# A change to a kernel

A Trainium2 kernel in raw Bass. Each change is traced through the code before it is run; then its result is given, and at the end why.

## The inputs

From the reference program:

~~~python
kernel_name = 'mk_conv_preact_d2_conv_nchw384_r2_e15f68'
~~~

The reference program's inputs, by name, type and shape:

~~~text
x: float32 [16, 192, 32, 32]
L0_conv_in_proj_w: float32 [844, 192]
L0_conv_conv_w: float32 [448, 1, 3, 3]
L0_conv_conv_b: float32 [448]
L0_conv_dt_bias: float32 [12]
L0_conv_A_log: float32 [12]
L0_conv_D: float32 [12]
L0_conv_norm_w: float32 [384]
L0_conv_norm_b: float32 [384]
L0_conv_out_proj_w: float32 [192, 384]
L1_conv_W_proj: float32 [416, 192]
L1_conv_b_proj: float32 [416]
L1_conv_A_log: float32 [192, 16]
L1_conv_D: float32 [192]
L1_conv_dt_bias: float32 [192]
L1_conv_W_out: float32 [192, 192]
L1_conv_b_out: float32 [192]
~~~

## The kernel

This version passes the check below. Parts that the changes do not touch are left out, as marked.

~~~python
from contextlib import ExitStack
import concourse.bass as bass
from concourse import mybir
ALU = mybir.AluOpType
ACT = mybir.ActivationFunctionType
F32 = mybir.dt.float32
BF16 = mybir.dt.bfloat16
AX_X = mybir.AxisListType.X
P = 128
B, C, H, W = 16, 192, 32, 32
L = H * W
Q = 128
NCH = L // Q
CB_ = C - P
GROUP = 6
GEPS = 1e-5
LEPS = 1e-5
DI = 384
NS = 32
NH = 12
HD = 32
# ... lines 22 to 28 stand in the diff
S1 = 16
PROJ1 = 2 * C + 2 * S1
BLK = 32
SG = P // BLK
NG = S1 // SG
NB = C // BLK
WB = P // BLK
HALF = L // 2
CPH = HALF // Q
# ... lines 38 to 50 stand in the diff
TAPW = 6
IML = (H + 2) * PW + 1
IMB = (H // 2 + 2) * PW + 1
STAGE = IML + 2
BSTAGE = IMB + 2
# ... lines 56 to 62 left out
COL_DB, COL_D, COL_BC = C, 2 * P, 2 * C
WCOLS = 2 * C + 2 * S1
PIECE = (0, 2)
# ... lines 66 to 68 left out
BIAS = {"dA": 0, "xdB": 1, "xA": 2, "BC": 3}
# ... lines 70 to 73 left out
SLOTS_DU, DRING, WRING, HRING, CRING = 4, 3, 2, 3, 6
# ... lines 75 to 100 left out
        self.sem, self.per_image = sem, per_image
    def at(self, n, k):
        return n * self.per_image + k
# ... lines 104 to 110 left out
def build(nc, scratch, x_d, inw_d, cw_d, cb_d, dtb_d, alog0_d, d0_d, nw_d, nb_d, outw_d,
          wp_d, bp_d, alog1_d, d1_d, dtb1_d, wo_d, bo_d, out_d):
    with ExitStack() as ctx:
        def sb(name, shape, dt=F32):
            return ctx.enter_context(nc.sbuf_tensor(name, shape, dt))
        def sem(name):
            return ctx.enter_context(nc.semaphore(name))
        def sig(name, per_image):
            return Signal(sem(name), per_image)
        bank = [ctx.enter_context(nc.psum_tensor(f"bank{i}", [P, 512], F32)) for i in range(8)]
        B_GATE, B_OUT, B_YSUM = 0, 1, 2
# ... lines 122 to 128 stand in the diff
        identb = sb("identb", [P, P], BF16)
        upper = sb("upper", [P, P])
        ones = sb("ones", [P, P])
        maskneg = sb("maskneg", [P, P], BF16)
        sel = sb("sel", [P, BLK])
        ga = sb("ga", [P, 43 * GROUP])
# ... lines 135 to 142 stand in the diff
        wo1a = sb("wo1a", [P, C])
        wo1b = sb("wo1b", [P, C])
        diag1a = sb("diag1a", [P, P])
        diag1b = sb("diag1b", [P, P])
# ... lines 147 to 153 stand in the diff
        nwc = sb("nwc", [P, XM])
        nbc = sb("nbc", [P, XM])
        aneg1 = sb("aneg1", [P, NG * NB])
        d1c = sb("d1c", [P, 2])
# ... lines 158 to 160 left out
        xb = sb("xb", [P, HALF])
        xna = sb("xna", [P, L])
        xnb = sb("xnb", [P, HALF])
        st = sb("st", [P, 2, 2, 6])
        mv = sb("mv", [P, 2, 2])
        spare = sb("spare", [P, 1])
        gm = sb("gm", [P, 2])
        gd = sb("gd", [P, 2])
        gq = sb("gq", [P, 2])
# ... lines 170 to 176 stand in the diff
        dtx = sb("dtx", [P, NCH, NH])
        dte = sb("dte", [P, NCH, NH])
        dtl = sb("dtl", [P, NCH, NH])
        dtu = sb("dtu", [P, NCH, NH])
        dt0 = sb("dt0", [P, NCH, NH])
        da0 = sb("da0", [P, NCH, NH])
        csum = sb("csum", [P, 2, NCH, NH])
        lndt = dtl
        ncs = sb("ncs", [P, NCH, NH])
        cexp = sb("cexp", [P, 2, NCH, NH])
        wend = sb("wend", [P, NCH, NH])
        state = sb("state", [P, DI])
# ... lines 189 to 192 left out
        ssd = sb("ssd", [P, 2 * NH * Q + 2 * (DI + P) + 4 * 2 * DI])
        at = [0]
# ... lines 195 to 197 left out
        att = part(2 * NH * Q).rearrange("p (a h q) -> p a h q", a=2, q=Q)
        xtok = part(2 * (DI + P)).rearrange("p (a d) -> p a d", a=2)
        xw = part(2 * DI).rearrange("p (a d) -> p a d", a=2)
        yint = part(2 * DI).rearrange("p (a d) -> p a d", a=2)
        y0 = part(2 * DI).rearrange("p (a d) -> p a d", a=2)
        yzt = part(2 * DI).rearrange("p (a m q) -> p a m q", a=2, q=Q)
        im = [ssd[:, o:o + 2 * IML].rearrange("p (k d) -> p k d", d=IML) for o in (6 * HALF, 0)]
        imb = ssd[:, 6 * HALF + 2 * IML:6 * HALF + 2 * IML + 2 * IMB].rearrange("p (k d) -> p k d", d=IMB)
        x1a = [sb(f"x1a{p}", [P, L]) for p in range(2)]
        x1b = [sb(f"x1b{p}", [P, HALF]) for p in range(2)]
        xcm = sb("xcm", [P, 3, HALF])
        bcrep = sb("bcrep", [P, NG, 2, HALF])
        delta = sb("delta", [P, 3, HALF])
        u1 = sb("u1", [P, 3, HALF])
        durep = sb("durep", [P, SLOTS_DU, 2, HALF])
        dec = sb("dec", [P, DRING, HALF])
        def decay_of(i):
            return dec[:, DECAY_HOME[i] - 8, :] if DECAY_HOME[i] >= 8 else bank[DECAY_HOME[i]][:, :]
        wr = sb("wr", [P, WRING, HALF])
        bcm = ssd[0:2 * S1, 12 * HALF:14 * HALF].rearrange("p (h t) -> p h t", h=2)
        kept = scratch.rearrange("a w c l -> a (w c l)").rearrange("a (h c k t) -> a h c k t", h=2, c=C, k=2)
        bc_d = nc.dram_tensor("bc_rows", (2, S1, 2, HALF), F32, kind="Internal").ap()
        hst = sb("hst", [P, HRING, HALF])
        carry = sb("carry", [P, HU])
        hc = sb("hc", [P, CRING, HALF])
        cwr = hc[:, 0, 0:8 * 9].rearrange("p (b t) -> p b t", t=9)
        eye = hc[:, 1, 0:BLK]
        y1a = sb("y1a", [P, HALF])
        y1b = sb("y1b", [P, HALF])
        attv = ssd[:, 0:2 * NH * Q]
        sp_e = attv[:, 0:3 * HALF].rearrange("p (c d) -> p c d", d=HALF)
        sp_l = attv[:, 3 * HALF:6 * HALF].rearrange("p (c d) -> p c d", d=HALF)
# ... lines 230 to 238 left out
        gdev_ready = sig("gdev_ready", 2)
        gvar_ps = sig("gvar_ps", 2)
        gve_ready = sig("gve_ready", 2)
        grstd_ready = sig("grstd_ready", 2)
# ... lines 243 to 248 stand in the diff
        dtx_ready = sig("dtx_ready", 1)
        dte_ready = sig("dte_ready", 1)
        dtl_ready = sig("dtl_ready", 1)
        da_ready = sig("da_ready", 1)
# ... lines 253 to 313 left out
        def bc(ap, shape):
            return ap.to_broadcast(shape)
        def chunk_at(s, stage):
            c, odd = divmod(s - SSD_AT - stage, 2)
# ... lines 318 to 328 left out
        nat0 = attv[:, 0:7 * C].rearrange("p (r c) -> p r c", c=C)
        nato = attv[:, 7 * C:11 * C].rearrange("p (r c) -> p r c", c=DI)
        natp = attv[:, 11 * C:15 * C].rearrange("p (r c) -> p r c", c=C)
        natw = y0[:, 0, :].rearrange("p (r c) -> p r c", c=C)
# ... lines 333 to 347 stand in the diff
            for m in range(XM):
                jobs.append((nato[0:n, r, m * P:(m + 1) * P], n, P, [(wo0[:, m, r * P:r * P + n], 0, n)]))
        for r in range(4):
            n = min(P, PROJ1 - r * P)
            for c0, kn, dst in ((0, P, wt1a), (P, CB_, wt1b)):
# ... lines 353 to 359 left out
                outs = [(dst[k0:k0 + kn, d:d + w], s, w) for d, s, w in cols for k0 in ((0,) if kn == P else (0, CB_))]
                jobs.append((natp[0:n, r, c0:c0 + kn], n, kn, outs))
        for r in range(2):
            n = P if r == 0 else CB_
            for c0, kn, dst in ((0, P, wo1a), (P, CB_, wo1b)):
                outs = [(dst[k0:k0 + kn, r * P:r * P + n], 0, n) for k0 in ((0,) if kn == P else (0, CB_))]
                jobs.append((natw[0:n, r, c0:c0 + kn], n, kn, outs))
        copies = []
        total = 0
        for j in jobs:
            total += len(j[3])
            copies.append(total)
        @block.sync
        def _(sp):
            n = [0]
            def load(dst, src):
                sp.dma_start(dst, src, allow_slow_non_contiguous=True).then_inc(s_wload, 16)
                n[0] += 1
            def load_x(k):
                sp.dma_start(xa[:, :], x_d[k, 0:P, :]).then_inc(x_loaded.sem, 16)
                for h in range(2):
                    sp.dma_start(xb[h * CB_:(h + 1) * CB_, :], x_d[k, P:C, h * HALF:(h + 1) * HALF]).then_inc(x_loaded.sem, 16)
            load_x(0)
            load(nat0[:, 0:6, :], inw_d[0:6 * P, :].rearrange("(r p) c -> p r c", p=P))
            load(nat0[0:PROJ0 - 6 * P, 6, :], inw_d[6 * P:PROJ0, :])
            load(nato[:, 0, :], outw_d[0:P, :])
            load(nato[0:CB_, 1, :], outw_d[P:C, :])
            load(natp[:, 0:3, :], wp_d[0:3 * P, :].rearrange("(r p) c -> p r c", p=P))
            load(natp[0:PROJ1 - 3 * P, 3, :], wp_d[3 * P:PROJ1, :])
            load(natw[:, 0, :], wo_d[0:P, :])
            load(natw[0:CB_, 1, :], wo_d[P:C, :])
            for r in range(4):
                q, rows = r // 2, slice(r * BLK, (r + 1) * BLK)
                taps = cw_d.rearrange("(b c) t -> c b t", c=BLK)
                for k in range(2):
                    load(cwr[rows, k:2 * XM:2, :], taps[:, 2 * q + k:4 * XM:4, :])
                load(cwr[rows, 2 * XM:2 * XM + 2, :], taps[:, 4 * XM:4 * XM + 2, :])
            for q in range(2):
                load(cbx[(1 - q) * CB_:(2 - q) * CB_, :], cb_d[0:DI].rearrange("(m p) -> p m", p=P)[q * CB_:(q + 1) * CB_, :])
# ... lines 399 to 405 stand in the diff
            load(nwc[:, :], nw_d.rearrange("(m p) -> p m", p=P))
            load(nbc[:, :], nb_d.rearrange("(m p) -> p m", p=P))
            for k in range(NB):
                for g in range(NG):
                    load(aneg1[:, g * NB + k:g * NB + k + 1], alog1_d[k * BLK:(k + 1) * BLK, g * SG:(g + 1) * SG])
            load(d1c[:, 0:1], d1_d[0:P].rearrange("(p a) -> p a", a=1))
            for h in range(2):
                load(d1c[h * CB_:(h + 1) * CB_, 1:2], d1_d[P:C].rearrange("(p a) -> p a", a=1))
            sp.wait_ge(s_const, 1)
            load(boc[:, 0:1], bo_d[0:P].rearrange("(p a) -> p a", a=1))
            def column(dst, src):
                load(dst, src.rearrange("(p a) -> p a", a=1))
# ... lines 418 to 427 left out
            def keep(par, which, src, piece, done):
                if piece == MID:
                    for h in range(2):
                        sp.dma_start(kept[par, h, P:C, which, :],
                                     src[h * CB_:(h + 1) * CB_, MID, :]).then_inc(done.sem, 16)
                else:
                    h = piece // 2
                    sp.dma_start(kept[par, h, 0:P, which, :], src[:, piece, :]).then_inc(done.sem, 16)
# ... lines 436 to 438 left out
            def read_block(j, par):
                hf, k = divmod(j, NB)
                src = kept[par, hf, k * BLK:(k + 1) * BLK, :, :].rearrange("d k t -> d (k t)").unsqueeze(1)
                dst = durep[:, j % SLOTS_DU, :, :].rearrange("p k t -> p (k t)")
                sp.dma_start(dst, bc(src, [BLK, SG, 2 * HALF])).then_inc(du_read[j % SLOTS_DU].sem, 16)
            def read_rows(hf, g):
                src = bc_d[hf, SG * g:SG * (g + 1), :, :].rearrange("n w t -> n (w t)").unsqueeze(0)
                dst = bcrep[:, g, :, :].rearrange("p w t -> p (w t)")
                sp.dma_start(dst, bc(src, [BLK, SG, 2 * HALF])).then_inc(bc_read[g].sem, 16)
# ... lines 448 to 480 left out
            def shifted_copies(n, u, scan):
                m = CONV_ORDER[u]
                sp.wait_ge(fill_copied.sem, fill_copied.at(n, IM_FILLS[u]))
                if m == 1 and scan:
# ... lines 485 to 495 stand in the diff
                    if end and s == OUT_AT:
                        sp.wait_ge(out_ready.sem, out_ready.at(b - 1, 4))
                        sp.dma_start(out_d[b - 1, 0:P, :], x1a[1 - par][:, :]).then_inc(stored.sem, 16)
                        for h in range(2):
                            sp.dma_start(out_d[b - 1, P:C, h * HALF:(h + 1) * HALF],
# ... lines 501 to 515 left out
                    if first:
                        for u, at in enumerate(IM_AT):
# ... lines 518 to 538 left out
        def _(pool):
            done = [0]
            def made_before(ins):
                done[0] += 1
                ins.then_inc(s_pool, 1)
                pool.wait_ge(s_pool, done[0])
# ... lines 545 to 550 stand in the diff
                made_before(nc.gpsimd.memset(t[:, :], 0.0))
            made_before(nc.gpsimd.memset(gb[CB_:P, :], 0.0))
            for t in (upper, ones, ga, gb[0:CB_, :]):
                made_before(nc.gpsimd.memset(t[:, :], 1.0))
            made_before(nc.gpsimd.memset(neghalf[:, :], -0.5))
# ... lines 556 to 562 stand in the diff
                made_before(nc.gpsimd.affine_select(out=t[:, :], in_=t[:, :], compare_op=ALU.not_equal, fill=1.0,
                                                    base=0, pattern=[[-1, P]], channel_multiplier=1))
            made_before(nc.gpsimd.affine_select(out=upper[:, :], in_=upper[:, :], compare_op=ALU.is_ge, fill=0.0,
                                                base=0, pattern=[[1, P]], channel_multiplier=-1))
            made_before(nc.gpsimd.affine_select(out=maskneg[:, :], in_=maskneg[:, :], compare_op=ALU.is_ge,
                                                fill=MASKED, base=0, pattern=[[1, P]], channel_multiplier=-1))
            for t, off in ((ga[:, :], 0), (gb[0:CB_, :], P)):
                v = t.rearrange("p (q r) -> p q r", r=GROUP)
                made_before(nc.gpsimd.affine_select(out=v, in_=v, compare_op=ALU.is_ge, fill=0.0, base=off,
                                                    pattern=[[-GROUP, 43], [0, GROUP]], channel_multiplier=1))
                made_before(nc.gpsimd.affine_select(out=v, in_=v, compare_op=ALU.is_ge, fill=0.0,
# ... lines 574 to 581 left out
            def scaled_x(n, c):
# ... lines 583 to 587 left out
                nc.gpsimd.tensor_tensor(xw[:, c % 2, :].rearrange("p (h d) -> p h d", d=HD),
                                        xtok[:, c % 2, 0:DI].rearrange("p (h d) -> p h d", d=HD),
                                        bc(wend[:, c, :].unsqueeze(2), [P, NH, HD]), ALU.mult).then_inc(xw_ready.sem, 1)
# ... lines 591 to 621 left out
            def run(b, par, scan, end, first, more):
                for s in range(SLOTS if scan or first else 2):
# ... lines 624 to 626 left out
                    elif scan:
# ... lines 628 to 637 left out
        def _(act):
            nc.scalar.preload_act_table_set(EXP_LN)
            act.wait_ge(s_const, 2)
            for j, (_, n, kn, outs) in enumerate(jobs):
                act.wait_ge(s_wps, j + 1)
                for dst, s, w in outs:
                    src = bank[j % 8][0:kn, s:s + w]
                    nc.scalar.copy(dst, src).then_inc(s_wev, 1)
# ... lines 646 to 648 left out
            nc.scalar.copy(ga[:, P + CB_:2 * P], ga[:, P:P + CB_]).then_inc(s_wev, 1)
            nc.scalar.copy(gb[0:CB_, P + CB_:2 * P], gb[0:CB_, P:P + CB_]).then_inc(s_wev, 1)
            act.wait_ge(s_wev, copies[-1] + 4)
            nc.scalar.copy(gb[CB_:P, 0:2 * P], gb[0:CB_, 0:2 * P]).then_inc(s_wev, 1)
            act.wait_ge(s_prep, PREPS)
            def staged(t, r0):
                return t[:, r0 * PW + 1:r0 * PW + 1 + 16 * PW].rearrange("p (r w) -> p r w", w=PW)[:, :, 0:W]
            def copy_conv(n, u):
                m = CONV_ORDER[u]
                act.wait_ge(conv_ps.sem, conv_ps.at(n, u + 1))
                for h in range(2):
                    t = slice(h * HALF, (h + 1) * HALF)
                    for q in range(2):
                        if m < XM:
                            r, r0 = slice(q * 64, q * 64 + 64), slice(h * 64, h * 64 + 64)
                            bias = cb if q == h else cbx
                            ins = nc.scalar.activation(xs[m][r, t], bank[CONV_BANKS[u][q]][r0, :], ACT.Silu, bias=bias[r0, m:m + 1])
                        else:
                            for j in range(2):
                                r = slice(64 * j + NS * q, 64 * j + NS * (q + 1))
                                t = slice(h * HALF + j * HALF // 2, h * HALF + (j + 1) * HALF // 2)
                                ins = nc.scalar.activation((bs, cs_)[q][0:NS, t], bank[CONV_BANKS[u][h]][r, 0:HALF // 2],
                                                           ACT.Silu, bias=cb[r, XM:XM + 1])
                    ins.then_inc(conv_done.sem, 1)
                nc.scalar.preload_act_table_set(EXP_LN)
# ... lines 674 to 692 stand in the diff
                if r == 0 and c == 0:
                    act.wait_ge(ncs_ready.sem, ncs_ready.at(n, 1))
                if r == 0 and c >= 2:
                    act.wait_ge(y_ps.sem, y_ps.at(n, c - 1))
                for k in range(HPB):
                    h = HPB * r + k
                    ins = nc.scalar.activation(att[:, c % 2, h, :], bank[ROW_BANKS[r]][:, k * Q:(k + 1) * Q], ACT.Exp,
                                               bias=ncs[:, c, h:h + 1])
                ins.then_inc(row_exp.sem, 1)
            def first_block(n, s, step, par, last, again):
# ... lines 703 to 708 stand in the diff
                    nc.scalar.activation(dte[:, :, :], dte[:, :, :], ACT.Exp, scale=-1.0).then_inc(dte_ready.sem, 1)
                    act.wait_ge(dte_ready.sem, dte_ready.at(n, 1))
                    nc.scalar.activation(dtl[:, :, :], dte[:, :, :], ACT.Ln, bias=1.0).then_inc(dtl_ready.sem, 1)
                for u, at in enumerate(CONV_AT):
# ... lines 713 to 723 left out
                if c >= 0:
# ... lines 725 to 727 left out
                    for m in range(XM):
                        ins = nc.scalar.activation(yzt[:, c % 2, m, :], bank[B_CBT][:, (m + 1) * Q:(m + 2) * Q],
# ... lines 730 to 735 left out
                if c >= 0:
# ... lines 737 to 741 left out
                    nc.scalar.copy(xtok[:, c % 2, :], bank[B_XY][:, :]).then_inc(xt_copied.sem, 1)
# ... lines 743 to 747 left out
            def copy_projected(n, k, last):
# ... lines 749 to 753 left out
                ps, w = bank[P1_BANKS[k]], BIAS[what]
                if what == "xdB":
                    rows_h = slice(h * CB_, (h + 1) * CB_)
                    nc.scalar.activation(xcm[rows_h, MID, :], ps[0:CB_, :], ACT.Identity, bias=p1b[0:CB_, w:w + 1])
                    nc.scalar.activation(delta[rows_h, MID, :], ps[CB_:P, :], ACT.Identity,
                                         bias=p1b[CB_:P, w:w + 1]).then_inc(p1_copied.sem, 1)
                elif what == "BC":
                    r = slice(h * 2 * S1, (h + 1) * 2 * S1)
                    nc.scalar.activation(bcm[:, h, :], ps[r, :], ACT.Identity, bias=p1b[r, w:w + 1]).then_inc(p1_copied.sem, 1)
                else:
                    dst = {"dA": delta, "xA": xcm}[what][:, PIECE[h], :]
                    nc.scalar.activation(dst, ps[:, :], ACT.Identity, bias=p1b[:, w:w + 1]).then_inc(p1_copied.sem, 1)
# ... lines 766 to 792 left out
            def copy_wide(n, hf):
                act.wait_ge(y_sum_ps.sem, y_sum_ps.at(n, HALF_BATCHES * hf + WIDE_BATCHES))
                nc.scalar.copy(y1a[:, :], bank[B_YSUM][:, :]).then_inc(y1_copied.sem, 1)
            def copy_rest(n, hf):
                r = slice(hf * CB_, (hf + 1) * CB_)
                act.wait_ge(y_sum_ps.sem, y_sum_ps.at(n, HALF_BATCHES * (hf + 1)))
                nc.scalar.copy(y1b[r, :], bank[B_YSUM][r, :]).then_inc(y1_copied.sem, 1)
# ... lines 800 to 811 left out
            def run(b, par, scan, end, first, more):
                step = Steps(act, act_steps, b + 1)
                mid_step = Steps(act, act_mid_steps, b)
                for s in range(SLOTS if scan or first else END_AT[1] + END_STEPS):
# ... lines 816 to 821 left out
                    if scan:
                        if 2 <= s < HU + 2:
                            act.wait_ge(scanned.sem, scanned.at(b, s - 1))
                            nc.scalar.copy(carry[:, s - 2:s - 1], hst[:, (s - 2) % HRING, HALF - 1:HALF]).then_inc(carried.sem, 1)
# ... lines 826 to 839 left out
        def _(dve):
            dve.wait_ge(s_const, 2)
            nc.vector.tensor_reduce(sel[:, :], ident[:, :].rearrange("p (c n) -> p c n", n=SG), AX_X, ALU.add).then_inc(s_prep, 1)
            nc.vector.tensor_reduce(eye, ident[:, :].rearrange("p (g c) -> p c g", c=BLK), AX_X, ALU.add).then_inc(s_prep, 1)
# ... lines 844 to 847 left out
            for r in range(4):
                rows = slice(r * BLK, (r + 1) * BLK)
                for off, tap in ((0, r % 2), (1, 2)):
                    if off == 0 or r % 2:
                        w = cwr[rows, :, :].rearrange("p b t -> p (b t)")[:, tap::3]
                        nc.vector.tensor_tensor(wv[rows, off, :, :], bc(eye[rows, :].unsqueeze(1), taps),
                                                bc(w.unsqueeze(2), taps), ALU.mult).then_inc(s_prep, 1)
            dve.wait_ge(s_wev, copies[-1] + 5)
            nc.vector.tensor_scalar(gb[:, 0:2 * P], gb[:, 0:2 * P], 0.5, None, ALU.mult).then_inc(s_prep, 1)
            nc.vector.tensor_tensor(p1b[:, 0:2], p1b[:, 0:2], p1b[:, 4:6], ALU.add).then_inc(s_prep, 1)
            nc.vector.tensor_scalar(diag1a[:, :], ident[:, :], d1c[:, 0:1], None, ALU.mult).then_inc(s_prep, 1)
            nc.vector.tensor_scalar(diag1b[:, :], ident[:, :], d1c[:, 1:2], None, ALU.mult).then_inc(s_prep, 1)
# ... lines 860 to 868 left out
            def group_deviation(n, g, step):
# ... lines 870 to 873 left out
                nc.vector.tensor_tensor(gq[:, :], gd[:, :], mv[:, :, 1], ALU.add).then_inc(gdev_ready.sem, 1)
            def group_variance(n, g):
                dve.wait_ge(gvar_ps.sem, gvar_ps.at(n, g + 1))
                nc.vector.tensor_scalar(gv[:, :], bank[4][:, 2:4], 1.0 / GROUP, GEPS, ALU.mult, ALU.add).then_inc(gve_ready.sem, 1)
            def normalise_groups(n, g, ta, tb):
                dve.wait_ge(grstd_ready.sem, grstd_ready.at(n, g + 1))
                nc.vector.tensor_scalar(xna[:, :], ta, gm[:, 0:1], gr[:, 0:1], ALU.subtract, ALU.mult).then_inc(xn_ready.sem, 1)
                nc.vector.tensor_scalar(xnb[:, :], tb, gm[:, 1:2], gr[:, 1:2], ALU.subtract, ALU.mult).then_inc(xn_ready.sem, 1)
# ... lines 882 to 886 left out
            def carry_state(n, c, step):
                sv = state[0:NS, :].rearrange("p (h d) -> p h d", d=HD)
                dve.wait_ge(state_ps.sem, state_ps.at(n, c + 1))
                if c == 0:
                    nc.vector.tensor_copy(state[0:NS, :], bank[B_STATE][0:NS, 0:DI]).then_inc(state_ready.sem, 1)
                    return
                step(nc.vector.tensor_tensor(sv, sv, bc(cexp[0:NS, 1, c, :].unsqueeze(2), [NS, NH, HD]), ALU.mult))
                nc.vector.tensor_tensor(state[0:NS, :], state[0:NS, :], bank[B_STATE][0:NS, 0:DI], ALU.add).then_inc(state_ready.sem, 1)
            def from_state(n, c):
                dve.wait_ge(inter_ps.sem, inter_ps.at(n, c))
                nc.vector.tensor_tensor(yint[:, c % 2, :].rearrange("p (h d) -> p h d", d=HD),
                                        bank[B_STATE][:, 0:DI].rearrange("p (h d) -> p h d", d=HD),
                                        bc(cexp[:, 0, c, :].unsqueeze(2), [P, NH, HD]), ALU.mult).then_inc(yint_ready.sem, 1)
            def plus_dx(n, c):
                dve.wait_ge(y_ps.sem, y_ps.at(n, c + 1))
                for m in range(XM):
                    ins = nc.vector.scalar_tensor_tensor(ydx[:, m, :], xs[m][:, c * Q:(c + 1) * Q], dcol[:, m:m + 1],
                                                         bank[B_XY][:, m * Q:(m + 1) * Q], ALU.mult, ALU.add)
                ins.then_inc(ydx_ready.sem, 1)
            def chunk_output(n, c, step):
# ... lines 907 to 909 left out
                if c == 0:
                    ins = nc.vector.tensor_copy(y0[:, 0, :], bank[B_XY][:, 0:DI])
                else:
                    dve.wait_ge(yint_ready.sem, yint_ready.at(n, c))
                    ins = nc.vector.tensor_tensor(y0[:, c % 2, :], yint[:, c % 2, :], bank[B_XY][:, 0:DI], ALU.add)
# ... lines 915 to 919 left out
                nc.vector.tensor_scalar(lve[:, c % 2:c % 2 + 1], lmv[:, c % 2, 1:2], LEPS, None, ALU.add).then_inc(lve_ready.sem, 1)
# ... lines 921 to 924 left out
            def attention(n, c):
# ... lines 926 to 928 left out
                nc.vector.tensor_tensor(a, a, bc(bank[B_CBT][:, 0:Q].unsqueeze(1), [P, NH, Q]), ALU.mult).then_inc(att_ready.sem, 1)
            def gate(n, c):
# ... lines 931 to 933 left out
                nc.vector.tensor_tensor(yz, yz, bank[B_GATE][:, 0:DI], ALU.mult).then_inc(gated.sem, 1)
            def residual(n, c, par):
                dve.wait_ge(o0_ps.sem, o0_ps.at(n, c + 1))
                t = slice(c * Q, (c + 1) * Q)
                nc.vector.tensor_tensor(x1a[par][:, t], bank[B_OUT][:, 0:Q], xa[:, t], ALU.add).then_inc(x1_ready.sem, 1)
                r, t = slice(c // CPH * CB_, (c // CPH + 1) * CB_), slice(c % CPH * Q, (c % CPH + 1) * Q)
                nc.vector.tensor_tensor(x1b[par][r, t], bank[B_OUT][r, Q:2 * Q], xb[r, t], ALU.add).then_inc(x1_ready.sem, 1)
            def first_block_soon(n, s, step, par, last, again):
                if s == 0:
# ... lines 943 to 952 stand in the diff
                    nc.vector.tensor_tensor(da0[:, :, :], dt0[:, :, :], bc(aneg0[:, :].unsqueeze(1), [P, NCH, NH]),
                                            ALU.mult).then_inc(da_ready.sem, 1)
                if s == 6:
                    step(nc.vector.tensor_scalar(lndt[:, :, :], dt0[:, :, :], TINY, None, ALU.max))
                    dve.wait_ge(cs_ps.sem, cs_ps.at(n, 1))
                    step(nc.vector.tensor_copy(csum[:, :, :, :].rearrange("p a c h -> p (a c h)"),
                                               bank[B_CSUM][:, 0:2 * NCH * NH]))
# ... lines 960 to 1036 left out
            def scan_unit(n, i, prev):
# ... lines 1038 to 1046 left out
                nc.vector.tensor_tensor_scan(hst[:, i % HRING, :], decay_of(i), wr[:, i % WRING, :],
                                             carry[:, g:g + 1] if hf else 0.0, ALU.mult, ALU.add).then_inc(scanned.sem, 1)
# ... lines 1049 to 1052 left out
            def run(b, par, scan, end, first, more):
# ... lines 1054 to 1056 left out
                for s in range(SLOTS if scan or first else END_AT[1] + END_STEPS):
# ... lines 1058 to 1062 left out
                    elif scan:
# ... lines 1064 to 1080 left out
        def _(pe):
            pe.wait_ge(s_const, 2)
            pe.wait_ge(s_wload, 16 * NLOADS)
            for j, (src, n, kn, outs) in enumerate(jobs):
                if j >= 8:
                    pe.wait_ge(s_wev, copies[j - 8])
                nc.tensor.transpose(bank[j % 8][0:kn, 0:n], src, ident[0:n, 0:n]).then_inc(s_wps, 1)
            pe.wait_ge(s_prep, PREPS)
            pe.wait_ge(s_wev, copies[-1])
            def mm(out, lhsT, rhs, start, stop):
                return nc.tensor.matmul(out, lhsT, rhs, start=start, stop=stop, skip_group_check=True)
            def group_sum(out, stats):
                for m in range(2):
                    mm(out[:, m:m + 1], ga[:, m * P:(m + 1) * P], stats[0], True, False)
                    ins = mm(out[:, m:m + 1], gb[:, m * P:(m + 1) * P], stats[1], False, True)
                return ins
            def group_means(n, g):
                pe.wait_ge(stats_ready.sem, stats_ready.at(n, 2 * g + 2))
                group_sum(bank[4 - g][:, 0:2], (mv[:, 0, 0:1], mv[:, 1, 0:1])).then_inc(gmean_ps.sem, 1)
            def group_variances(n, g):
# ... lines 1101 to 1145 stand in the diff
                pe.wait_ge(im_landed[slot].sem, im_landed[slot].at(n, 16 * 8 * (1 + (m == 2))))
                mm(bank[CONV_BANKS[u][0]][:, 0:1], ident[:, :], ident[:, 0:1], True, False)
                for y in range(3):
                    for off in range(2):
                        for h in range(2):
                            for q in range(2):
                                for k in range(2):
                                    rows = slice(q * 64, q * 64 + 64)
                                    w = wcv[rows, 24 * off + 3 * (2 * m + k) + y, :]
                                    if m < XM:
                                        v, p0, r0 = im[slot][rows, k, :], (16 * h + y) * PW + off, (2 * h + k) * BLK
                                        v = windows(v, p0, 16)
                                    else:
                                        v = windows(imb[rows, k, :], (8 * h + y) * PW + off, 8)
                                        r0 = (2 * h + k) * BLK
                                    o = bank[CONV_BANKS[u][q]][r0:r0 + BLK, 0:v.shape[1] * W].rearrange("p (r w) -> p r w", w=W)
                                    ins = mm(o, w, v, y == 0 and off == 0, y == 2 and off == 1)
                ins.then_inc(conv_ps.sem, 1)
            def rows(n, c, r):
                ps = bank[ROW_BANKS[r]]
                for k in range(HPB):
                    h = HPB * r + k
                    nc.tensor.matmul(ps[:, k * Q:(k + 1) * Q], bc(csum[:, 0, c, h:h + 1], [P, P]), ident[:, :],
                                     start=(k == 0), stop=False, is_transpose=True, skip_group_check=True)
                mm(ps[:, :].rearrange("p (h q) -> p h q", q=Q), identb[:, :],
                   bc(maskneg[:, :].unsqueeze(1), [P, HPB, Q]), False, True).then_inc(row_ps.sem, 1)
            def transposed_x(n, c):
                t = slice(c * Q, (c + 1) * Q)
                if c == CPH:
# ... lines 1175 to 1177 left out
                for m in range(XM):
                    nc.tensor.transpose(bank[B_XY][:, m * P:(m + 1) * P], xs[m][:, t], ident[:, :])
                nc.tensor.transpose(bank[B_XY][:, DI:DI + P], bs[:, t], ident[:, :]).then_inc(xt_ps.sem, 1)
            def b_by_c(n, c):
                t = slice(c * Q, (c + 1) * Q)
# ... lines 1183 to 1186 left out
                mm(bank[B_CBT][:, 0:Q], bs[:, t], cs_[:, t], True, True).then_inc(cb_ps.sem, 1)
            def own_state(n, c):
# ... lines 1189 to 1191 left out
                mm(bank[B_STATE][:, 0:DI], xtok[:, c % 2, DI:DI + P], xw[:, c % 2, :], True, True).then_inc(state_ps.sem, 1)
            def from_state(n, c):
                pe.wait_ge(state_ready.sem, state_ready.at(n, c))
                mm(bank[B_STATE][:, 0:DI], cs_[:, c * Q:(c + 1) * Q], state[:, :], True, True).then_inc(inter_ps.sem, 1)
            def chunk_output(n, c):
                t = slice(c * Q, (c + 1) * Q)
# ... lines 1198 to 1202 left out
                for h in range(NH):
                    r0, q0 = h % HPB * HD, h // HPB * Q
                    ins = mm(bank[B_XY][r0:r0 + HD, q0:q0 + Q], xtok[:, c % 2, h * HD:(h + 1) * HD], att[:, c % 2, h, :],
                             True, True)
                ins.then_inc(y_ps.sem, 1)
            def output_by_token(n, c):
                pe.wait_ge(ydx_ready.sem, ydx_ready.at(n, c + 1))
                for m in range(XM):
                    ins = nc.tensor.transpose(bank[B_XY][:, m * Q:(m + 1) * Q], ydx[:, m, :], ident[:, :])
                ins.then_inc(yb_ps.sem, 1)
            def transposed_y(n, c):
# ... lines 1214 to 1218 left out
                for m in range(XM):
                    ins = nc.tensor.transpose(bank[B_CBT][:, (m + 1) * Q:(m + 2) * Q],
                                              y0[:, c % 2, m * P:(m + 1) * P], ident[:, :])
                ins.then_inc(yt_ps.sem, 1)
            def gate(n, c):
                t = slice(c * Q, (c + 1) * Q)
                if c >= 1:
                    pe.wait_ge(gated.sem, gated.at(n, c))
                for m in range(XM):
                    o = bank[B_GATE][:, m * Q:(m + 1) * Q]
                    mm(o, wt0a[:, m * P:(m + 1) * P], xna[:, t], True, False)
                    ins = mm(o, wtz[:, c // CPH, m * P:(m + 1) * P], xnb[:, c % CPH * Q:(c % CPH + 1) * Q], False, True)
                ins.then_inc(z_ps.sem, 1)
            def projected(n, c):
# ... lines 1233 to 1235 left out
                r = c // CPH * CB_
                for m, (r, w) in enumerate(((0, P), (r, CB_))):
                    for j in range(XM):
                        ins = mm(bank[B_OUT][r:r + w, m * Q:(m + 1) * Q], wo0[:, j, m * P:m * P + w], yzt[:, c % 2, j, :],
                                 j == 0, j == XM - 1)
                ins.then_inc(o0_ps.sem, 1)
            def first_block(n, s, again):
                for k, at in enumerate(FILL_AT):
# ... lines 1244 to 1251 stand in the diff
                if s == 6:
                    pe.wait_ge(da_ready.sem, da_ready.at(n, 1))
                    pe.wait_ge(fill_copied.sem, fill_copied.at(n, 7))
                    w = NCH * NH
                    mm(bank[B_CSUM][:, 0:w], upper[:, :], da0[:, :, :].rearrange("p c h -> p (c h)"), True, True)
                    mm(bank[B_CSUM][:, w:2 * w], ones[:, :], da0[:, :, :].rearrange("p c h -> p (c h)"), True, True).then_inc(cs_ps.sem, 1)
                c = chunk_at(s, 0)
                if c >= 0:
# ... lines 1260 to 1264 left out
                    rows(n, c, 0)
# ... lines 1266 to 1268 left out
                for stage, job in ((2, own_state), (6, gate), (4, output_by_token), (8, projected)):
                    c = chunk_at(s, stage)
                    if c >= 0 and (stage != 2 or c < NCH - 1):
                        job(n, c)
                c = chunk_at(s, 1)
                if c >= 0:
# ... lines 1275 to 1278 left out
                    rows(n, c, 1)
                if chunk_at(s, 3) >= 0:
                    chunk_output(n, chunk_at(s, 3))
                if c >= 0:
                    if c >= 1:
                        pe.wait_ge(row_exp.sem, row_exp.at(n, NRB * c))
                    rows(n, c, 2)
# ... lines 1286 to 1300 left out
            def project(n, j):
                what = P1_PIECES[j]
                c0, w = {"xA": (0, P), "xdB": (P, P), "dA": (COL_D, P), "BC": (COL_BC, 2 * S1)}[what]
                outs = [bank[P1_BANKS[2 * j + h]][(h * w if what == "BC" else 0):(h * w if what == "BC" else 0) + w, :]
# ... lines 1305 to 1307 left out
                for h in range(2):
                    rows = slice(h * CB_, (h + 1) * CB_)
                    mm(outs[h], wt1b[rows, c0:c0 + w], xnb[rows, :], False, True).then_inc(p1_ps.sem, 1)
# ... lines 1311 to 1315 left out
            def sum_states(n, k, prev):
# ... lines 1317 to 1323 left out
                for i in range(BATCH * k, BATCH * (k + 1)):
                    g, blk = unit(i)
                    r0 = BLK * blk if blk < WB else hf * CB_ + BLK * (blk - WB)
                    ins = mm(bank[B_YSUM][r0:r0 + BLK, :], sel[:, :], hc[:, i % CRING, :], False, g == NG - 1)
                ins.then_inc(y_sum_ps.sem, 1)
            def finish(n, s, h, par):
# ... lines 1330 to 1336 left out
                o = bank[B_LAST[h][m]][r if m else slice(0, P), :]
                if not late and m:
                    mm(o, ident[r, r], x1b[par][r, :], True, False).then_inc(x1_ps.sem, 1)
                elif not late:
                    mm(o, ident[:, :], x1a[par][:, t], True, False).then_inc(x1_ps.sem, 1)
                else:
                    pe.wait_ge(x1_ps.sem, x1_ps.at(n, 2 * h + m + 1))
                    pe.wait_ge(y1_copied.sem, y1_copied.at(n, 2 * (h + 1)))
                    mm(o, wo1a[:, c], y1a[:, :], False, False)
                    mm(o, wo1b[r, c], y1b[r, :], False, True).then_inc(o1_ps.sem, 1)
            def run(b, par, scan, end, first, more):
                for s in range(SLOTS if scan or first else END_AT[1] + END_STEPS):
# ... lines 1349 to 1351 left out
                    elif scan and s > 2 and (s - 2) % BATCH == 0:
# ... lines 1353 to 1380 left out
NLOADS = 79
PREPS = 14
DVE_STEPS = 35
DVE_EARLY_STEPS = 4
# ... lines 1385 to 1391 stand in the diff
        ("L0_conv_D", (NH,)), ("L0_conv_norm_w", (DI,)), ("L0_conv_norm_b", (DI,)),
        ("L0_conv_out_proj_w", (C, DI)), ("L1_conv_W_proj", (PROJ1, C)), ("L1_conv_b_proj", (PROJ1,)),
        ("L1_conv_A_log", (C, S1)), ("L1_conv_D", (C,)), ("L1_conv_dt_bias", (C,)),
        ("L1_conv_W_out", (C, C)), ("L1_conv_b_out", (C,))]
def kernel(**inputs):
# ... lines 1397 to 1402 left out
    for name, shape in _INS:
        a = _np.ascontiguousarray(inputs[name]).reshape(shape)
        arrays[f"in_{name}_dram"] = a
        args.append(nc.dram_tensor(f"in_{name}_dram", shape, _mybir.dt.from_np(a.dtype), kind="ExternalInput").ap())
    args.append(nc.dram_tensor("out_0_dram", (B, C, L), _mybir.dt.float32, kind="ExternalOutput").ap())
# ... lines 1408 to 1410 left out
    return r.results[0]["out_0_dram"].reshape(B, C, H, W)
~~~

## The check

Each version is built for the chip and then run in the instruction-level simulator with its race detector on. The run must end, and the outputs must be finite and agree with the reference within bounds. A version can fail by a data race, a semaphore race, a deadlock, NaN or inf, wrong values, a read of memory that it has not written, or a refusal by the build. The simulator fills memory that was never written with NaN and refuses most reads of bytes that still belong to an earlier tile.

## Change 1, to the kernel above

~~~diff
--- before.py
+++ after.py
@@ -22,7 +22,7 @@
 XM = DI // P
 CONVD = DI + 2 * NS
 PROJ0 = 2 * DI + 2 * NS + NH
-ZD = DI + NH
+BC0, DT0 = 2 * DI, 2 * DI + 2 * NS
 HPB = 4
 NRB = NH // HPB
 MASKED = -1e30
@@ -38,13 +38,13 @@
 HU = NG * NB
 UNITS = 2 * HU
 SLOTS = UNITS
-FILLS = 9
-FILL_AT = (0, 0, 1, 1, 1, 1, 2, 2, 2)
-FILL_COPY_AT = (0, 0, 1, 1, 2, 2, 2, 3, 3)
+FILLS = 8
+FILL_AT = (0, 0, 1, 1, 1, 1, 2, 2)
+FILL_COPY_AT = (0, 0, 1, 1, 2, 2, 3, 3)
 CONV_ORDER = (0, 3, 1, 2)
 CONV_AT = (3, 5, 7, 10)
 IM_AT = (2, 3, 4, 7)
-IM_FILLS = (2, 6, 4, 9)
+IM_FILLS = (2, 6, 4, 8)
 CONV_BANKS = ((6, 7), (4, 5), (6, 7), (4, 5))
 BC_CONV = 1
 PW = W + 1
@@ -122,7 +122,7 @@
         B_XY, B_CBT, B_STATE = 3, 4, 5
         B_LAST = ((6, 7), (0, 1))
         FILL_BANKS = (3, 4, 5)
-        B_CSUM = 3
+        B_CSUM, B_DT = 3, 5
         ROW_BANKS = (6, 6, 7)
         P1_BANKS = (3, 5, 4, 4, 3, 5, 6, 7)
         ident = sb("ident", [P, P])
@@ -135,8 +135,8 @@
         gb = sb("gb", [P, 43 * GROUP])
         neghalf = sb("neghalf", [P, 2])
         wt0a = sb("wt0a", [P, PROJ0])
-        wt0b = sb("wt0b", [P, PROJ0 - ZD])
-        wtz = sb("wtz", [P, 2, ZD])
+        wt0b = sb("wt0b", [P, PROJ0 - DI])
+        wtz = sb("wtz", [P, 2, DI])
         wo0 = sb("wo0", [P, XM, C])
         wt1a = sb("wt1a", [P, WCOLS])
         wt1b = sb("wt1b", [P, WCOLS])
@@ -147,7 +147,8 @@
         wcv = sb("wcv", [P, 8 * TAPW, BLK])
         cb = sb("cb", [P, XM + 1])
         cbx = sb("cbx", [P, XM])
-        dtb = sb("dtb", [P, NH])
+        dtb = sb("dtb", [P, 1])
+        dtt = sb("dtt", [P, HALF])
         aneg0 = sb("aneg0", [P, NH])
         dcol = sb("dcol", [P, XM])
         ydx = sb("ydx", [P, XM, Q])
@@ -170,7 +171,7 @@
         gv = sb("gv", [P, 2])
         gr = sb("gr", [P, 2])
         stage = [sb(f"stage{k}", [P, STAGE]) for k in range(2)]
-        bcst = sb("bcst", [P, BSTAGE])
+        bcst = [sb(f"bcst{h}", [P, BSTAGE]) for h in range(2)]
         xs = [sb(f"xs{m}", [P, L]) for m in range(XM)]
         bs = sb("bs", [P, L])
         cs_ = sb("cs_", [P, L])
@@ -243,6 +244,8 @@
         xn_ready = sig("xn_ready", 4)
         fill_ps = sig("fill_ps", FILLS)
         fill_copied = sig("fill_copied", FILLS)
+        dtt_ready = sig("dtt_ready", 2)
+        dt_ps = sig("dt_ps", 1)
         im_landed = [sig("im_landed0", 16 * 8 * 2), sig("im_landed1", 16 * 8), sig("im_landed_bc", 16 * 8)]
         conv_ps = sig("conv_ps", len(CONV_ORDER))
         conv_done = sig("conv_done", 2 * len(CONV_ORDER))
@@ -333,15 +336,12 @@
         jobs = []
         for r in range(7):
             n = min(P, PROJ0 - r * P)
-            parts = [(0, n, r * P if r < 3 else ZD + (r - 3) * P)]
-            if r == 6:
-                parts = [(0, 2 * NS, ZD + DI), (2 * NS, NH, DI)]
-            jobs.append((nat0[0:n, r, 0:P], n, P, [(wt0a[:, d:d + w], s, w) for s, w, d in parts]))
+            d = r * P
+            jobs.append((nat0[0:n, r, 0:P], n, P, [(wt0a[:, d:d + n], 0, n)]))
             outs = []
-            for s, w, d in parts:
-                for h in range(2):
-                    k = slice(h * CB_, (h + 1) * CB_)
-                    outs.append((wtz[k, h, d:d + w] if d < ZD else wt0b[k, d - ZD:d - ZD + w], s, w))
+            for h in range(2):
+                k = slice(h * CB_, (h + 1) * CB_)
+                outs.append((wtz[k, h, d:d + n] if d < DI else wt0b[k, d - DI:d - DI + n], 0, n))
             jobs.append((nat0[0:n, r, P:C], n, CB_, outs))
         for r in range(2):
             n = P if r == 0 else CB_
@@ -399,7 +399,7 @@
             load(cb[:, 0:XM], cb_d[0:DI].rearrange("(m p) -> p m", p=P))
             for h in range(2):
                 load(cb[h * 2 * NS:(h + 1) * 2 * NS, XM:XM + 1], cb_d[DI:CONVD].rearrange("(p a) -> p a", a=1))
-            load(dtb[:, :], dtb_d.partition_broadcast(P))
+            load(dtb[2 * NS:2 * NS + NH, :], dtb_d.rearrange("(p a) -> p a", a=1))
             load(aneg0[:, :], alog0_d.partition_broadcast(P))
             for h in range(NH):
                 load(dcol[(h % HPB) * HD:(h % HPB + 1) * HD, h // HPB:h // HPB + 1], d0_d[h:h + 1].partition_broadcast(HD))
@@ -485,11 +485,12 @@
                     sp.wait_ge(delta_ready.sem, delta_ready.at(n - 1, 3))
                 if m == 2:
                     sp.wait_ge(conv_ps.sem, conv_ps.at(n, 1))
-                src, dst, w, slot = (stage[m % 2], im[m % 2], IML, m % 2) if m < XM else (bcst, imb, IMB, 2)
+                dst, w, slot = (im[m % 2], IML, m % 2) if m < XM else (imb, IMB, 2)
                 for q in range(2):
                     for x in range(2):
                         for k in range(2):
-                            r, r0 = (2 * q + x) * BLK, (2 * q + k) * BLK
+                            r = (2 * q + x) * BLK
+                            src, r0 = (stage[m % 2], (2 * q + k) * BLK) if m < XM else (bcst[q], k * BLK)
                             sp.dma_start(dst[r:r + BLK, k, :], src[r0:r0 + BLK, x:x + w]).then_inc(im_landed[slot].sem, 16)
             def traffic(b, par, scan, end, first, load_next):
                 for s in range(SLOTS):
@@ -545,6 +546,7 @@
             for h in range(2):
                 made_before(nc.gpsimd.memset(wtz[(1 - h) * CB_:(2 - h) * CB_, h, :], 0.0))
             made_before(nc.gpsimd.memset(p1b[:, :], 0.0))
+            made_before(nc.gpsimd.memset(dtt[:, :], 0.0))
             nc.gpsimd.memset(boc[:, :], 0.0).then_inc(s_const, 1)
             pool.wait_ge(s_const, 1)
             for t in (ident, identb, maskneg):
@@ -556,7 +558,7 @@
             for t in (bs, cs_, state):
                 made_before(nc.gpsimd.memset(t[:, :], 0.0))
             made_before(nc.gpsimd.memset(mv[:, :, :], 0.0))
-            for t in stage + [bcst]:
+            for t in stage + bcst:
                 made_before(nc.gpsimd.memset(t[:, :], 0.0))
             made_before(nc.gpsimd.memset(wcv[:, :, :], 0.0))
             for t in (ident, identb):
@@ -674,19 +676,19 @@
             def copy_fill(n, k):
                 ps = bank[FILL_BANKS[k % 3]]
                 act.wait_ge(fill_ps.sem, fill_ps.at(n, k + 1))
-                if k == 6:
-                    ins = nc.scalar.copy(dtx[:, :, :].rearrange("p c h -> p (c h)"), ps[:, 0:NCH * NH])
-                elif k == 4:
-                    ins = nc.scalar.copy(staged(bcst, 1), ps[:, :].rearrange("p (r w) -> p r w", w=W))
-                elif k == 5:
-                    r = 17 * PW + 1
-                    nc.scalar.copy(bcst[0:64, r:r + W], ps[0:64, 0:W])
-                    ins = nc.scalar.copy(bcst[64:P, 1:W + 1], ps[64:P, 0:W])
+                m, h = FILL_TILES[k]
+                by_row = ps[:, :].rearrange("p (r w) -> p r w", w=W)
+                if m == XM:
+                    nc.scalar.copy(staged(bcst[h], 1)[0:2 * NS, :, :], by_row[0:2 * NS, :, :])
+                    if h == 0:
+                        return
+                    r, other = 17 * PW + 1, bank[FILL_BANKS[(k - 1) % 3]]
+                    nc.scalar.copy(bcst[1][0:2 * NS, 1:W + 1], other[0:2 * NS, HALF - W:HALF]).then_inc(fill_copied.sem, 1)
+                    ins = nc.scalar.copy(bcst[0][0:2 * NS, r:r + W], ps[0:2 * NS, 0:W])
                 else:
-                    m, h = FILL_TILES[k]
                     if m == 2:
                         act.wait_ge(im_landed[0].sem, im_landed[0].at(n, 16 * 8))
-                    ins = nc.scalar.copy(staged(stage[m % 2], 1 + 16 * h), ps[:, :].rearrange("p (r w) -> p r w", w=W))
+                    ins = nc.scalar.copy(staged(stage[m % 2], 1 + 16 * h), by_row)
                 ins.then_inc(fill_copied.sem, 1)
             def exp_rows(n, c, r):
                 act.wait_ge(row_ps.sem, row_ps.at(n, NRB * c + r + 1))
@@ -703,6 +705,12 @@
                 for k, at in enumerate(FILL_COPY_AT):
                     if s == at:
                         copy_fill(n, k)
+                if s == 3:
+                    act.wait_ge(dt_ps.sem, dt_ps.at(n, 1))
+                    by_half = bank[B_DT][:, :].rearrange("p (c h k) -> p h c k", c=CPH, h=2)
+                    for h in range(2):
+                        ins = nc.scalar.copy(dtx[:, h * CPH:(h + 1) * CPH, :], by_half[:, 1 - h, :, 0:NH])
+                    ins.then_inc(dtx_ready.sem, 1)
                 if s == 4:
                     act.wait_ge(dtx_ready.sem, dtx_ready.at(n, 1))
                     step(nc.scalar.activation(dte[:, :, :], dtx[:, :, :], ACT.Abs))
@@ -943,10 +951,11 @@
                     if last:
                         dve.wait_ge(p1_ps.sem, p1_ps.at(n - 1, K_ALL))
                     normalise_groups(n, 0, xa[:, :], xb[:, :])
-                if s == 3:
-                    dve.wait_ge(fill_copied.sem, fill_copied.at(n, 7))
-                    nc.vector.tensor_tensor(dtx[:, :, :], dtx[:, :, :], bc(dtb[:, :].unsqueeze(1), [P, NCH, NH]),
-                                            ALU.add).then_inc(dtx_ready.sem, 1)
+                if s == 2:
+                    dve.wait_ge(fill_ps.sem, fill_ps.at(n, 6))
+                    for h in range(2):
+                        nc.vector.tensor_scalar(dtt[(1 - h) * CB_:(1 - h) * CB_ + NH, :], bank[FILL_BANKS[(4 + h) % 3]][2 * NS:2 * NS + NH, :],
+                                                dtb[2 * NS:2 * NS + NH, :], None, ALU.add).then_inc(dtt_ready.sem, 1)
                 if s == 5:
                     dve.wait_ge(dtl_ready.sem, dtl_ready.at(n, 1))
                     step(softplus(dtx[:, :, :], dte[:, :, :], dtl[:, :, :], dtu[:, :, :], dt0[:, :, :], step))
@@ -1101,45 +1110,33 @@
                 pe.wait_ge(gdev_ready.sem, gdev_ready.at(n, g + 1))
                 group_sum(bank[4][:, 2:4], (gq[:, 0:1], gq[:, 1:2])).then_inc(gvar_ps.sem, 1)
             def fill(n, k):
-                ps = bank[FILL_BANKS[k % 3]]
                 if k == 0:
                     pe.wait_ge(xn_ready.sem, xn_ready.at(n, 2))
-                if k in (4, 5, 6):
-                    pe.wait_ge(fill_copied.sem, fill_copied.at(n, k - 2))
-                if k == 6:
-                    for c in range(NCH):
-                        h, o = c // CPH, ps[:, c * NH:(c + 1) * NH]
-                        mm(o, xna[:, c * Q:(c + 1) * Q], wt0a[:, DI:ZD], True, False)
-                        ins = mm(o, xnb[:, c % CPH * Q:(c % CPH + 1) * Q], wtz[:, h, DI:ZD], False, True)
-                    ins.then_inc(fill_ps.sem, 1)
-                elif k in (4, 5):
-                    pieces = []
-                    for h in range(2):
-                        w, x = (HALF, h) if k == 4 else (W, 1 - h)
-                        t0 = 0 if k == 4 or h == 0 else HALF - W
-                        pieces.append((ps[64 * h:64 * (h + 1), 0:w], x, slice(t0, t0 + w)))
-                    for o, x, t in pieces:
-                        mm(o, wt0a[:, ZD + DI:PROJ0], xna[:, x * HALF + t.start:x * HALF + t.stop], True, False)
-                    for o, x, t in pieces:
-                        rows = slice(x * CB_, (x + 1) * CB_)
-                        ins = mm(o, wt0b[rows, DI:DI + 2 * NS], xnb[rows, t], False, True)
-                    ins.then_inc(fill_ps.sem, 1)
-                else:
-                    m, h = FILL_TILES[k]
-                    ps = [bank[FILL_BANKS[(k + h) % 3]] for h in range(2)]
-                    for h in range(2):
-                        if k + h >= 3:
-                            pe.wait_ge(fill_copied.sem, fill_copied.at(n, k + h - 2))
-                        mm(ps[h][:, :], wt0a[:, ZD + m * P:ZD + (m + 1) * P], xna[:, h * HALF:(h + 1) * HALF], True, False)
-                    for h in range(2):
-                        rows = slice(h * CB_, (h + 1) * CB_)
-                        mm(ps[h][:, :], wt0b[rows, m * P:(m + 1) * P], xnb[rows, :], False, True).then_inc(fill_ps.sem, 1)
+                m, h = FILL_TILES[k]
+                c0, w = DI + m * P, P if m < XM else 2 * NS + NH
+                ps = [bank[FILL_BANKS[(k + h) % 3]] for h in range(2)]
+                for h in range(2):
+                    if k + h >= 3:
+                        pe.wait_ge(fill_copied.sem, fill_copied.at(n, k + h - 2))
+                    if k + h == 7:
+                        pe.wait_ge(dtt_ready.sem, dtt_ready.at(n, 1))
+                    mm(ps[h][0:w, :], wt0a[:, c0:c0 + w], xna[:, h * HALF:(h + 1) * HALF], True, False)
+                for h in range(2):
+                    rows = slice(h * CB_, (h + 1) * CB_)
+                    mm(ps[h][0:w, :], wt0b[rows, m * P:m * P + w], xnb[rows, :], False, True).then_inc(fill_ps.sem, 1)
+            def step_lengths(n):
+                pe.wait_ge(dtt_ready.sem, dtt_ready.at(n, 2))
+                pe.wait_ge(fill_copied.sem, fill_copied.at(n, 6))
+                for c in range(CPH):
+                    ins = nc.tensor.transpose(bank[B_DT][:, c * P:(c + 1) * P], dtt[:, c * Q:(c + 1) * Q], ident[:, :])
+                ins.then_inc(dt_ps.sem, 1)
             def windows(v, p0, n):
                 return v[:, p0:p0 + n * PW].rearrange("p (r w) -> p r w", w=PW)[:, :, 0:W]
             def conv(n, u):
                 m = CONV_ORDER[u]
                 slot = m % 2 if m < XM else 2
                 if u == 1:
+                    pe.wait_ge(dtx_ready.sem, dtx_ready.at(n, 1))
                     pe.wait_ge(fill_copied.sem, fill_copied.at(n, FILLS))
                 elif u >= 2:
                     pe.wait_ge(conv_done.sem, conv_done.at(n, 2 * (u - 1)))
@@ -1244,8 +1241,10 @@
                     if s == at:
                         if k == 0 and again is not None:
                             pe.wait_ge(p1_copied.sem, p1_copied.at(n - 1, K_ALL))
-                        if k not in FILL_TILES or FILL_TILES[k][1] == 0:
+                        if FILL_TILES[k][1] == 0:
                             fill(n, k)
+                if s == 2:
+                    step_lengths(n)
                 for u, at in enumerate(CONV_AT):
                     if s == at:
                         conv(n, u)
@@ -1385,7 +1384,7 @@
 ACT_STEPS = 2
 DVE_MID_STEPS = 6
 ACT_MID_STEPS = 2
-FILL_TILES = {0: (0, 0), 1: (0, 1), 2: (1, 0), 3: (1, 1), 7: (2, 0), 8: (2, 1)}
+FILL_TILES = {k: (m, k % 2) for k, m in enumerate((0, 0, 1, 1, XM, XM, 2, 2))}
 TINY = 1.1754944e-38
 _INS = [("x", (B, C, L)), ("L0_conv_in_proj_w", (PROJ0, C)), ("L0_conv_conv_w", (CONVD, 9)),
         ("L0_conv_conv_b", (CONVD,)), ("L0_conv_dt_bias", (NH,)), ("L0_conv_A_log", (NH,)),
~~~

### Trace

1. The hunks in order.
   - Constants: `ZD` goes and `BC0, DT0` come.
   - `FILLS` goes 9→8, with `FILL_AT`, `FILL_COPY_AT` and `IM_FILLS` changed.
   - `B_DT = 5`.
   - `wt0b` is 460 wide and `wtz` is [P,2,384].
   - `dtb` is [P,1] and `dtt` [P,512] is new.
   - `bcst` becomes two tiles.
   - Signals `dtt_ready` (2) and `dt_ps` (1) are new.
   - The weight transposition jobs lose their split.
   - The `dtb` load goes to partitions 64:76.
   - Shifted copies read `bcst[q]`.
   - Pool clears `dtt` and both `bcst` tiles.
   - ACT: `copy_fill` is rewritten, and `dtx` is copied from bank 5 at s=3.
   - DVE: bias add into `dtt` at s=2, replacing the add at s=3.
   - PE: uniform `fill`, new `step_lengths`, an extra wait in `conv` u=1, and the call at s=2.
   - `FILL_TILES` covers k=0..7.

2. Weight columns. The rows of the input weight are z 0:384, x 384:768, BC 768:832, dt 832:844. With `d = r * P`, r=0..2 go to `wtz` 0:384. r=3..5 go to `wt0b` 0:384. r=6 has n=76 and goes to `wt0b` 384:460, exactly its width. `fill` uses `c0 = DI + m * P`, so m=3 gives `wt0a` 768:844 and `wt0b` 384:460, which agree. `gate` reads columns 0:384 of `wt0a` and `wtz`, still z. Job counts are recomputed through `copies`, and the `s_wev` waits all use `copies`. One `dtb` load replaces one, so `NLOADS` 79 holds. No prep is added or removed.

3. Counts of `fill_copied`. k=0..3 add one each, giving 4. k=4 returns without an increment. k=5 increments on the `bcst[1]` halo copy (5) and again through `ins` (6). k=6 and k=7 give 8 = `FILLS`. `fill_ps` gets one per tile, 8 in all. `IM_FILLS` (2,6,4,8) for tiles 0, XM, 1, 2 matches these counts.

4. Bank reuse in `fill`. Banks for k=0..7 are 3,4,5,3,4,5,3,4.
   - k=3 waits for 1 (bank 3, k=0 copied), k=4 for 2, k=5 for 3, k=6 for 4 (k=3 copied).
   - k=7 overwrites bank 4, last filled by k=4. Could it pass before both reads by ACT? It waits for 5, and that increment sits on the copy from `other`, `bank[FILL_BANKS[(5 - 1) % 3]]` = bank 4, the last ACT read there.
   - The DVE read of bank 4 is the h=0 add, covered by `dtt_ready.at(n, 1)`. Closed.

5. Bank 5 and `step_lengths`. k=5's readers are the DVE add h=1 (`dtt_ready` 2), ACT's main copy, and the halo into `bcst[0]` (increment 6). PE waits for both signals before transposing. The next bank 5 writer is `conv` u=1, banks (4,5), at s=5. It waits for `dtx_ready` 1, set on the second ACT copy out of bank 5, and for `fill_copied` 8, which frees bank 4. `B_CSUM`=3 at s=6 waits for 7, which is k=6 out of bank 3. Closed.

6. Do ACT and DVE collide in banks 4 and 5? DVE waits for `fill_ps` 6 and reads partitions 64:76. ACT may be reading the same bank at 0:64. The Trainium skill's PSUM page says two engines in one bank collide only within a 32-partition quadrant. Here they are quadrant 2 against quadrants 0 and 1, so there is no collision. PE's writes to these banks are held off by steps 4 and 5.

7. Accumulation bits. A 76-column output with start touches quadrants 0..2 of its bank. The second matmul adds over the same 76 partitions and 512 columns. The two interleaved groups lie in different banks. Rows 76:96 hold stale data with the bit set, but nobody reads them and every later group there begins with start. The four transposes into bank 5 accumulate nothing. Harmless.

8. Values through `dtt`. h=0 reads bank 4 and writes partitions 64:76; h=1 reads bank 5 and writes 0:12. The inputs sit at partition 64, as does the `dtb` scalar loaded at 64:76. After the transpose, column c*128+p holds `dtt` partition p. The view `(c h k) -> p h c k` has k=64, and `1 - h` picks block 1 for half 0 and block 0 for half 1. The output chunks are 0:4 and 4:8, with shapes [P,4,12] on both sides. The halves land correctly.

9. Is every byte of `dtt` written before PE reads it? Pool clears all of it with `made_before`, ahead of the `s_const` increment that DVE and PE wait past. The clear precedes DVE's writes. Rewriting for n+1 follows `fill_ps.at(n+1, 6)`, a later PE matmul than image n's transposes. PE completes matmuls in program order by the skill, so the old read is over.

10. The BC staging. `staged(bcst[h], 1)` fills rows 1..16. `bcst[1]` row 0 gets half 0's last 32 columns. `bcst[0]` row 17, offsets 562:594, gets half 1's first 32. The outer rows stay zero from the memset. The DMA reads x:x+595 with x at most 1, so 596 of 597 elements, from partitions 0:64. `imb` still receives half q in partitions 64q, as `conv` and `copy_conv` expect. SP waits for 6, the last ACT write of the group in a FIFO queue. `stage[0]` reuse by k=6 keeps its `im_landed[0]` wait because `m == 2`.

11. `dtx` ownership. ACT writes it at s=3 and increments `dtx_ready` once. ACT waits on that at s=4, and DVE's softplus at s=5 is behind `dtl_ready`, which follows ACT's reads of `dtx`. Its old DVE add is gone along with its wait on `fill_copied` 7, which only guarded that add.

12. Is there a cycle? PE s=1 needs `fill_copied` 1..3 from ACT s=0 and 1. DVE s=2 needs `fill_ps` 6 from PE s=1. ACT s=2 copies k=4 and 5 from PE s=1. PE s=2 then needs `fill_copied` 6 and `dtt_ready` 2. ACT s=3 needs `fill_ps` 8, `im_landed[0]` 128 from SP s=2, and `dt_ps` from PE s=2. SP s=3 needs 6 from ACT s=2. Each wait points to work issued earlier. Scan units interleaved on DVE and ACT are partly left out; the printed PE scan work begins only at s>2, so no printed edge closes a loop.

13. Space, per partition. Growth: `dtt` +2048, second `bcst` +2388, `wt0b` +48, `wtz` −96, `dtb` −44, so +4344 bytes. In fp32 words the tensors come to:
   - constants and masks 1062; weights, `wo0`, diagonals 4120; `wcv` to `ydx` 2455; small columns 32;
   - `xa`, `xb`, `xna`, `xnb` 3072; small stats 40; stages 3444; `xs`, `bs`, `cs_` 5120; dt group and state 1536;
   - `ssd` 7168; `x1` 3072; `xcm`, `delta`, `u1` 4608; `bcrep` 4096; `durep` 4096; `dec` 1536; `wr` 1024; `hst` 1536; `carry` 24; `hc` 3072; `y1` 1024.

   The sum is 52137 words, or 208,548 bytes, against about 208 KiB. That leaves about 4,444 bytes for left-out small tiles such as `p1b`, `boc`, `lve`, `lmv` and for padding. The declarations left out at 189 to 192 cannot be summed, so a narrow margin remains.

14. Operand legality. The DVE add has one PSUM input, an SBUF pointer scalar and an SBUF output, all starting at 0 or 64. Transposes are fp32 [128,128] with 128 output columns, inside one bank. ACT writes 12-wide runs to SBUF. All are legal.

15. Weighing. No fault was found. The riskiest new access is `step_lengths` overwriting bank 5 while ACT and DVE read fill 5 from it; it is closed by `pe.wait_ge(dtt_ready.sem, dtt_ready.at(n, 2))` and `pe.wait_ge(fill_copied.sem, fill_copied.at(n, 6))`. The remaining doubts are the space margin and unseen scan ordering. The forecast is a pass.

Verdict before the run: it passes the check (chance of passing: 86 in 100).

### Result

The version passed the check. It also gave the right result on a Trainium2 chip.

## Why change 1 passed

A near version failed with a data race:

~~~text
PsumBankConflict: PSUM bank conflict (core 0): PE WRITE(bank5) and the earlier PE WRITE(bank5) both use PSUM bank 5, partitions 0-31, and nothing orders them: the earlier instruction is PE instruction #61 and engine PE is only synchronized with PE instructions through #52. PSUM collision: two Tensor Engine matmuls from different row tiles (stationary operands at SBUF partitions 64 and 0, tiling mode 64x128) write the same PSUM bank quadrant (partitions 0-127 and 0-127) without ordering. The PE array runs different row tiles of one tiling mode concurrently; on trn2 this is NRT error 1004 (PSUM_COLLISION) at 4 or more fp32 columns per matmul and silently wrong sums at 1-2 columns.
[cut]
~~~

From that version to this one:

~~~diff
--- before.py
+++ after.py
@@ -708,5 +708,8 @@
                 if s == 3:
                     act.wait_ge(dt_ps.sem, dt_ps.at(n, 1))
-                    nc.scalar.copy(dtx[:, :, :], bank[B_DT][:, :].rearrange("p (c k) -> p c k", c=NCH)[:, :, 0:NH]).then_inc(dtx_ready.sem, 1)
+                    by_half = bank[B_DT][:, :].rearrange("p (c h k) -> p h c k", c=CPH, h=2)
+                    for h in range(2):
+                        ins = nc.scalar.copy(dtx[:, h * CPH:(h + 1) * CPH, :], by_half[:, 1 - h, :, 0:NH])
+                    ins.then_inc(dtx_ready.sem, 1)
                 if s == 4:
                     act.wait_ge(dtx_ready.sem, dtx_ready.at(n, 1))
@@ -1125,9 +1128,6 @@
                 pe.wait_ge(dtt_ready.sem, dtt_ready.at(n, 2))
                 pe.wait_ge(fill_copied.sem, fill_copied.at(n, 6))
-                mm(bank[B_DT][:, 0:1], ident[:, :], ident[:, 0:1], True, True)
-                for c in range(NCH):
-                    rows = slice((1 - c // CPH) * CB_, (2 - c // CPH) * CB_)
-                    ins = nc.tensor.transpose(bank[B_DT][:, c * CB_:(c + 1) * CB_], dtt[rows, c % CPH * Q:(c % CPH + 1) * Q],
-                                              ident[rows, rows])
+                for c in range(CPH):
+                    ins = nc.tensor.transpose(bank[B_DT][:, c * P:(c + 1) * P], dtt[:, c * Q:(c + 1) * Q], ident[:, :])
                 ins.then_inc(dt_ps.sem, 1)
             def windows(v, p0, n):
~~~

The place that could most easily break is `step_lengths`, which writes both halves of `dtt` into bank 5. The near version transposed 64-partition slices: `rows` is 64:128 for chunks 0 to 3 and 0:64 for chunks 4 to 7. Those are two row tiles of one tiling mode, writing the same quadrants of bank 5 with no wait between them. Its message says exactly this: stationary operands at partitions 64 and 0, mode 64x128, bank 5. The pair is likely a transpose of chunks 0 to 3 and one of chunks 4 to 7. The leading `mm(bank[B_DT][:, 0:1], ...)` stands before all eight, so it could not separate them.

This version issues four transposes of `dtt[:, c * Q:(c + 1) * Q]` against the full `ident[:, :]`. Each spans all 128 rows, so no second row tile exists. ACT's `by_half[:, 1 - h, :, 0:NH]` then undoes the changed layout.

The deciding rule, from the message and the Trainium skill's PSUM page, is that different row tiles of one tiling mode may not write one bank quadrant unordered. `fill` still uses row tiles 0 and 64 in its 64-partition matmuls, but within one call these two go to different banks; from one call to the next the `fill_copied` waits order them. The earlier fill of bank 5 is ordered by `pe.wait_ge(fill_copied.sem, fill_copied.at(n, 6))` and the wait on `dtt_ready` 2.

The trace in hindsight. The forecast was right, but the deciding risk was only half closed. Steps 5 and 14 carry it: the waits before bank 5 is rewritten, and transposes of "fp32 [128,128]". No step asked about row tiles; step 7 says the interleaved groups "lie in different banks" only for accumulation bits.

Step 13 is off by one: "small stats 40" should be 39 (24 + 4 + 1 + 10). The sum is then 52136 words, 208,544 bytes, leaving about 4,448 rather than "4,444".

Steps 12 and 13 rested on left-out lines, the scan interleaving and the small tiles whose declarations are not printed. The pass settles both doubts for this build: it fits and does not deadlock.

To carry over. When a change adds transposes or matmuls on 64-partition slices, check whether slices starting at partitions 0 and 64 write the same PSUM bank quadrant with no wait between them; full 128-row operands avoid the second row tile.
